# A change to a kernel

A Trainium2 kernel in Tile. Each change is traced through the code before it is run; then its result is given, and at the end why.

## The inputs

From the reference program:

~~~python
kernel_name = 'mk_perceiver_d2_seqx_r4_4dc64f'
~~~

The reference program's inputs, by name, type and shape:

~~~text
x: float32 [16, 64, 256]
ctx_1024: float32 [16, 1601, 256]
L0_xattn_Wq: float32 [256, 256]
L0_xattn_bq: float32 [256]
L0_xattn_Wk: float32 [256, 256]
L0_xattn_bk: float32 [256]
L0_xattn_Wv: float32 [256, 256]
L0_xattn_bv: float32 [256]
L0_attn_in_proj_w: float32 [1024, 256]
L0_attn_in_proj_b: float32 [1024]
L0_attn_conv_w: float32 [512, 1, 4]
L0_attn_conv_b: float32 [512]
L0_attn_x_proj_w: float32 [48, 512]
L0_attn_dt_proj_w: float32 [512, 16]
L0_attn_dt_proj_b: float32 [512]
L0_attn_A_log: float32 [512, 16]
L0_attn_D_param: float32 [512]
L0_attn_out_proj_w: float32 [256, 512]
L0_attn_out_proj_b: float32 [256]
L0_ffn_W_fc: float32 [1024, 256]
L0_ffn_W_proj: float32 [256, 1024]
L1_xattn_Wq: float32 [256, 256]
L1_xattn_bq: float32 [256]
L1_xattn_Wk: float32 [256, 256]
L1_xattn_bk: float32 [256]
L1_xattn_Wv: float32 [256, 256]
L1_xattn_bv: float32 [256]
L1_xattn_Wo: float32 [256, 256]
L1_xattn_bo: float32 [256]
L1_attn_Wq: float32 [256, 256]
L1_attn_bq: float32 [256]
L1_attn_Wk: float32 [256, 256]
L1_attn_bk: float32 [256]
L1_attn_Wv: float32 [256, 256]
L1_attn_bv: float32 [256]
L1_attn_Wo: float32 [256, 256]
L1_attn_bo: float32 [256]
L1_attn_Wtq: float32 [2, 256]
L1_attn_btq: float32 [2]
L1_attn_Wfq: float32 [256, 2]
L1_attn_bfq: float32 [256]
L1_ffn_gate_w: float32 [256, 8]
L1_ffn_gate_b: float32 [8]
L1_ffn_w1: float32 [8, 256, 256]
L1_ffn_b1: float32 [8, 256]
L1_ffn_w2: float32 [8, 256, 256]
L1_ffn_b2: float32 [8, 256]
~~~

## The kernel

This version passes the check below. Parts that the changes do not touch are left out, as marked.

~~~python
import math
from contextlib import ExitStack
import numpy as np
import concourse.bass as bass
import concourse.tile as tile
from concourse import mybir
from concourse.masks import make_identity
from concourse._compat import with_exitstack
F32 = mybir.dt.float32
BF16 = mybir.dt.bfloat16
F32R = mybir.dt.float32r
AF = mybir.ActivationFunctionType
ALU = mybir.AluOpType
AX = mybir.AxisListType
PSUM = bass.MemoryType.PSUM
P = 128
B, L, D = 16, 64, 256
NT = B * L
KC = D // P
NQ = B // 4
LK = 1601
NKB = LK // P
KTAIL = LK - NKB * P
KCHUNKS = ((0, 4), (4, 7), (7, 10), (10, 13))
DIN = 512
NE = DIN // P
DST = 16
DTR = 16
DCONV = 4
DFF = 1024
NF = DFF // P
H, DH = 16, 16
NX = 8
EPS = 1e-5
NEG = -3.0e38
CX_BUFS, CT_BUFS = 9, 8
AFTER = {1: "f0 s0 b0", 3: "f1 s1 b1", 5: "f2 s2 b2", 7: "f3 s3 b3"}
LATER = (1,)
RANKS = {}
LATE = "l2 l3 m0 m1 m2 m3"
SPIKES_AT = (
# ... lines 42 to 54 left out
class Group:
    def __init__(self, xs, q0, nq):
        self.q0, self.tiles = q0, xs[q0 : q0 + nq]
        self.nt = 2 * nq
        self.nb = 2 * self.nt
        self.t = self.nb * L
        self.b0 = 4 * q0
    def x(self, i):
        return self.tiles[i // 2][:, i % 2, :]
    def x2(self, i):
        return self.tiles[i // 2]
@with_exitstack
def kernel_body(ctx: ExitStack, tc: tile.TileContext, a: dict, out: bass.AP):
    nc = tc.nc
    cpool = ctx.enter_context(tc.tile_pool(name="const", bufs=1))
    ln_pool = {}
    stp = ctx.enter_context(tc.tile_pool(name="stat", bufs=4))
    drp = ctx.enter_context(
        tc.tile_pool(name="dram", bufs=2, space=bass.MemoryType.DRAM)
    )
    psm = ctx.enter_context(tc.tile_pool(name="psm", bufs=2, space=PSUM))
    class Lane:
        def __init__(self, name, banks, pool, bufs):
            self.name, self.banks, self.pool, self.bufs = name, banks, pool, bufs
            self.turn = 0
        def mm(self, shape=(P, 512)):
            self.turn = (self.turn + 1) % len(self.banks)
            tag = self.banks[self.turn]
            return psm.tile(
                list(shape), F32, tag=tag, name="mm", bufs=1 if tag in "eg" else 2
            )
        def t2(self, shape=(P, 512), dt=F32):
            return self.pool.tile(
                list(shape), dt, tag="t2" + self.name, name="t2", bufs=self.bufs
            )
        def small(self, shape, tag, dt=F32):
            return stp.tile(list(shape), dt, tag=self.name + tag, name=tag, bufs=2)
    lane = [None]
    def mm(shape=(P, 512)):
        return lane[0].mm(shape)
    def t2(shape=(P, 512)):
        return lane[0].t2(shape)
    def small(shape, tag, dt=F32):
        return lane[0].small(shape, tag, dt)
    def behind(ins, first):
        tc.add_manual_dep(
            ins.ins, first.ins.name,
            mybir.DependencyInfo(
                mybir.DependencyClass.NoSync, mybir.DependencyReason.DATA
            ),
            reason="issue order",
        )
    last_load = [None]
    def dma(out, in_):
        ins = nc.sync.dma_start(out=out, in_=in_)
        if last_load[0] is not None:
            behind(ins, last_load[0])
        last_load[0] = ins
    ident = cpool.tile([P, P], F32, name="ident")
    make_identity(nc, ident)
    identb = cpool.tile([P, P], BF16, name="identb")
    nc.vector.tensor_copy(identb, ident)
    eye64 = cpool.tile([P, L], F32, name="eye64")
    nc.vector.tensor_add(eye64, ident[:, 0:L], ident[:, L:P])
    halves = cpool.tile([P, P], F32, name="halves")
# ... lines 120 to 122 left out
    causal = cpool.tile([P, L], F32, name="causal")
    nc.gpsimd.memset(causal, 1.0)
    for r in range(2):
        nc.gpsimd.affine_select(
            out=causal[r * L : (r + 1) * L, :],
            in_=causal[r * L : (r + 1) * L, :],
            compare_op=ALU.is_ge,
            fill=0.0,
            base=0,
            pattern=[[-1, L]],
            channel_multiplier=1,
        )
    cneg = cpool.tile([P, 8, L], BF16, name="cneg")
    nc.vector.tensor_scalar(
        cneg, causal.unsqueeze(1).to_broadcast([P, 8, L]), -1.0, -NEG, ALU.add, ALU.mult
    )
    hsel = cpool.tile([P, 4], F32, name="hsel")
    nc.vector.tensor_reduce(
        hsel,
        ident.rearrange("p (q s d) -> p s q d", s=4, d=DH // 2),
        AX.XY,
        ALU.add,
    )
    edesc = cpool.tile([P, NX], F32, name="edesc")
    for e in range(NX):
        nc.gpsimd.memset(edesc[:, e : e + 1], float(NX - e))
    halfs = cpool.tile([P, 2], F32, name="halfs")
    nc.gpsimd.memset(halfs[:, 0:1], -0.5)
    nc.gpsimd.memset(halfs[:, 1:2], 0.5)
    lpb = cpool.tile([P, len(LOG1P_ROOTS)], F32, name="lpb")
    for k, (re, _) in enumerate(LOG1P_ROOTS):
        nc.gpsimd.memset(lpb[:, k : k + 1], -LOG1P_K * re)
    xs = [cpool.tile([P, 2, D], F32, name=f"x{q}") for q in range(NQ)]
    def load_x(q):
        dma(out=xs[q], in_=a["x"].rearrange("(q i p) d -> q p i d", q=NQ, p=P)[q])
    def load(pool, name, shape, src):
        t = pool.tile(shape, F32, name=name)
        dma(out=t, in_=src)
        return t
    def load_w(pool, name):
        rows, cols = a[name].shape
        return load(
            pool, name, [P, rows // P, cols], a[name].rearrange("(c p) n -> p c n", p=P)
        )
    def load_parts(pool, name, stage, engine):
        rows, cols = a[name].shape
        shape = [P, rows // P, cols]
        dma(out=stage, in_=a[name].rearrange("(c p) n -> p c n", p=P))
        parts = [pool.tile(shape, F32R, name=f"{name}{k}") for k in range(2)]
        for c in range(shape[1]):
            for o in range(0, cols, 512):
                e = min(o + 512, cols)
                split(stage[:, c, o:e], *(t[:, c, o:e] for t in parts), engine)
        return parts
    def load_row(pool, name):
        n = a[name].shape[0]
        return load(pool, name, [P, n], a[name].partition_broadcast(P))
    turn = [0]
    def evac(dst, src):
        turn[0] = (turn[0] + 1) % 3
        if turn[0] < 2:
            nc.scalar.copy(dst, src)
        else:
            nc.vector.tensor_copy(dst, src)
    def power(out, v, e):
        e = halfs[:, 0:1] if e < 0 else halfs[:, 1:2]
        nc.gpsimd.tensor_tensor(out, v, e.to_broadcast(v.shape), ALU.pow)
    def split(src, hi, lo, engine):
        nc.scalar.copy(hi, src)
        engine.tensor_sub(lo, src, hi.bitcast(F32))
    def ht_tile(g, name):
        k = lane[0].name
        return ln_pool[k].tile(
            [P, KC, g.t], F32, tag=f"hT{k}", name=name, bufs=1 if k == "f" else 2
        )
    def layernorm(g, parts=False):
        h = ln_pool[lane[0].name].tile(
            [P, g.nt, D], F32, tag=f"lnh{lane[0].name}", name="h", bufs=1
        )
        hT = ht_tile(g, "hT")
        if parts:
            hT = [t.bitcast(F32R) for t in (hT, ht_tile(g, "hTlo"))]
        mv = small([P, g.nt, 2], "mv")
        for i in range(g.nt):
            st = small([P, 6], "bst")
            nc.vector.bn_stats(st, g.x(i))
            nc.vector.bn_aggr(mv[:, i, :], st)
        rstd = small([P, g.nt], "rstd")
        nc.gpsimd.tensor_scalar(rstd, mv[:, :, 1], EPS, None, ALU.add)
        power(rstd, rstd, -0.5)
        for i in range(g.nt):
            nc.vector.tensor_scalar(
                h[:, i, :], g.x(i), mv[:, i, 0:1], rstd[:, i : i + 1],
                ALU.subtract, ALU.mult,
            )
        for c0 in range(0, KC, 4 // g.nt):
            nk = 4 // g.nt
            pt = mm()
            for c in range(nk):
                for j in range(g.nt):
                    k = c * g.nt + j
                    nc.tensor.transpose(
                        pt[:, k * P : (k + 1) * P],
                        h[:, j, (c0 + c) * P : (c0 + c + 1) * P],
                        ident,
                    )
            if parts:
                split(
                    pt, *(t[:, c0 : c0 + nk, :].rearrange("p c t -> p (c t)") for t in hT),
                    nc.vector,
                )
            else:
                evac(hT[:, c0 : c0 + nk, :].rearrange("p c t -> p (c t)"), pt)
        return h, hT
    def add_row(g, row):
        for t in g.tiles:
            nc.gpsimd.tensor_add(t, t, rows(row, 2))
    def proj_T(w, src, oc, ps=None, first=None):
        nk = w.shape[1]
        if ps is None:
            ps = mm([P, src.shape[-1]])
        for kc in range(nk):
            ins = nc.tensor.matmul(
                ps, w[:, kc, oc * P : (oc + 1) * P], src[:, kc, :],
                start=(kc == 0), stop=(kc == nk - 1),
            )
            if first is not None:
                behind(ins, first)
        return ps
    def proj_parts(w, src, oc, ps):
        nk = w[0].shape[1]
        for kc in range(nk):
            for n, (u, v) in enumerate(((0, 0), (0, 1), (1, 0))):
                nc.tensor.matmul(
                    ps, w[u][:, kc, oc * P : (oc + 1) * P], src[v][:, kc, :],
                    start=(kc == 0 and n == 0), stop=(kc == nk - 1 and n == 2),
                )
        return ps
    def proj_tok(srcT, w, i):
        nk = w.shape[1]
        ps = mm([P, 2, D])
        for j in range(2):
            for kc in range(nk):
                nc.tensor.matmul(
                    ps[:, j, :],
                    srcT[:, kc, (i + j) * P : (i + j + 1) * P],
# ... lines 269 to 273 left out
    def rows(t, n):
        return t.unsqueeze(1).to_broadcast([P, n, t.shape[-1]])
    blocks = [(j, P if j < NKB else KTAIL) for j in range(NKB + 1)]
    def l0_cross_weights(wp):
        w = {}
        w["wqT"] = load_w(wp, "L0_xattn_WqT")
        w["wkT"] = load_w(wp, "L0_xattn_WkT")
        w["bq"] = load(wp, "L0_xattn_bq", [P, KC], a["L0_xattn_bq"])
        w["bk"] = w["wkT"][:, :, D : D + 1]
        return w
    def l0_cross_prep(wp, w):
        w["qk"] = wp.tile([P, KC, D + 1], F32, name="wqk")
# ... lines 286 to 293 left out
        ps = mm([P, 3])
# ... lines 295 to 305 left out
        w["qkb"] = wp.tile([P, 3], F32, name="qkb")
        nc.vector.tensor_copy(w["qkb"], ps)
    def l0_cross(gs, wp, cp0, cp, wide, then):
        query, w = {}, {}
        def queries(g):
            h, hT = layernorm(g)
            add_row(g, w["bv"])
            qkT = wide.tile([P, KC, g.t], F32, tag="qkT", name="qkT", bufs=2)
            ps = mm([P, KC, g.t])
            for c in range(KC):
                proj_T(w["qk"], hT, c, ps[:, c, :])
                nc.scalar.activation(
                    qkT[:, c, :], ps[:, c, :], AF.Identity, bias=w["qkb"][:, c : c + 1]
                )
            ps = mm([P, g.nt])
            for i in range(g.nt):
                for kc in range(KC):
                    nc.tensor.matmul(
                        ps[:, i : i + 1], hT[:, kc, i * P : (i + 1) * P],
                        w["qk"][:, kc, D : D + 1],
                        start=(kc == 0), stop=(kc == KC - 1),
# ... lines 327 to 333 left out
        def width(q):
            return sum(n for _, n in blocks[slice(*KCHUNKS[q])])
        def load_transposed(k):
            ctr = {}
            for q in range(nch):
                j0, wd = KCHUNKS[q][0], width(q)
                for r in range(2):
                    t = cp.tile([P, KC, 512], F32, tag="cT", name="cT", bufs=CT_BUFS)
# ... lines 342 to 349 left out
        def load_keys(k, cp, bufs, chunks=range(len(KCHUNKS))):
            nat = {}
            for q in chunks:
                j0, j1 = KCHUNKS[q]
                jf = min(j1, NKB)
                for r in range(2):
                    c = cp.tile([P, 4, D], F32, tag="cx", name="cx", bufs=bufs)
# ... lines 357 to 367 left out
        def transposed(nat, q, r):
            j0, j1 = KCHUNKS[q]
            wd = width(q)
            t = cp0.tile([P, KC, 512], F32, tag="cT", name="cT", bufs=6)
            for kc in range(KC):
                pt = psm.tile([P, 512], F32, tag=("ht", "da")[r], name="ct")
# ... lines 374 to 379 left out
                if kc == r:
                    nc.scalar.copy(t[:, kc, :wd], pt[:, :wd])
                else:
                    nc.vector.tensor_copy(t[:, kc, :wd], pt[:, :wd])
            return t
        def scores(k, ctr, nat=None):
            g, i, qkT, qb = query[k]
            pr = wide.tile([P, LK], F32, tag="pr", name="pr", bufs=2)
# ... lines 388 to 415 left out
        def values(k, nat, pr, rs):
            g, i = query[k][:2]
            o_ps = psm.tile([P, D], F32, tag="e", name="o", bufs=1)
            for q in range(nch):
# ... lines 420 to 425 left out
                prT = wide.tile([P, 4, P], F32, tag="prT", name="prT", bufs=2)
# ... lines 427 to 445 left out
            f_ps = mm([P, D])
            for kc in range(KC):
                nc.tensor.matmul(
                    f_ps, oT[:, kc, :], w["wv"][:, kc, :],
                    start=(kc == 0), stop=(kc == KC - 1),
                )
            nc.vector.tensor_add(g.x(i), g.x(i), f_ps)
        last = 2 * NQ - 1
        nat = {0: load_keys(0, cp0, 8, (0,))}
        w |= l0_cross_weights(wp)
        nat[0] |= load_keys(0, cp0, 8, (1, 2, 3))
        l0_cross_prep(wp, w)
        w["wv"] = load_w(wp, "L0_xattn_Wv")
        w["bv"] = load_row(wp, "L0_xattn_bv")
        queries(gs[0])
        ctr = load_transposed(1)
        then(-1)
        ready = scores(0, {}, nat[0])
        for k in range(last + 1):
            coming = None
            if k in LATER:
                values(k, nat.pop(k), *ready)
            if k < last:
                coming = scores(k + 1, ctr)
                if k == 0:
                    nat[k + 1] = load_keys(k + 1, cp, CX_BUFS)
                    then(-2)
                if k + 1 < last:
                    ctr = load_transposed(k + 2)
                if k > 0:
                    nat[k + 1] = load_keys(k + 1, cp, CX_BUFS)
            if k not in LATER:
                values(k, nat.pop(k), *ready)
            if k % 2 == 0 and k < last - 1:
                queries(gs[k // 2 + 1])
            ready = coming
            then(k)
    def l0_ssm_weights(wp):
        n = "L0_attn_"
        w = {}
        w["in_w"] = load_w(wp, n + "in_proj_wT")
        w["in_b"] = load(wp, "in_b", [P, 2 * NE], a[n + "in_proj_b"])
        w["conv_w"] = load(wp, "conv_w", [P, NE, DCONV], a[n + "conv_w"])
        w["conv_b"] = load(wp, "conv_b", [P, NE], a[n + "conv_b"])
        w["xp_w"] = load_w(wp, n + "x_proj_wT")
        w["dt_w"] = load(wp, "dt_w", [DTR, DIN], a[n + "dt_proj_wT"])
        w["dt_b"] = load(wp, "dt_b", [P, NE], a[n + "dt_proj_b"])
        w["A_log"] = load(wp, "A_log", [P, NE, DST], a[n + "A_log"])
        w["D"] = load(wp, "D", [P, NE], a[n + "D_param"])
        w["out_w"] = load_w(wp, n + "out_proj_wT")
        w["out_b"] = load_row(wp, n + "out_proj_b")
        return w
    def l0_ssm_prep(wp, w):
        w["am"] = wp.tile([P, NE, DST], F32, name="am")
        nc.scalar.activation(w["am"], w["A_log"], AF.Exp)
        nc.vector.tensor_scalar(w["am"], w["am"], -1.0, None, ALU.mult)
        for k in ("conv_w", "conv_b"):
            nc.vector.tensor_scalar(w[k], w[k], 0.5, None, ALU.mult)
        cb = wp.tile([P, NE], F32, name="cb")
        nc.vector.tensor_mul(cb, w["conv_w"][:, :, DCONV - 1], w["in_b"][:, :NE])
        nc.vector.tensor_add(w["conv_b"], w["conv_b"], cb)
        w["res_b"] = wp.tile([P, NE], F32, name="res_b")
        nc.vector.tensor_scalar(w["res_b"], w["in_b"][:, NE:], 0.5, None, ALU.mult)
        w["xpad"] = []
        for k in range(2):
            xp = wp.tile([P, 4, L + DCONV - 1], F32, name=f"xpad{k}")
            nc.gpsimd.memset(xp[:, :, 0 : DCONV - 1], 0.0)
            w["xpad"].append(xp)
    def l0_ssm_front(g, w, sp):
        h, hT = layernorm(g)
        add_row(g, w["out_b"])
        st = {"hT": hT}
        u = sp.tile([P, NE, g.t], F32, tag="u", name="u", bufs=2)
        delta = sp.tile([P, NE, g.t], F32, tag="delta", name="delta", bufs=2)
        st |= {"u": u, "delta": delta}
        for c0 in range(0, NE, 2):
            ps = mm([P, 2, g.t])
            cv = t2([P, 2, g.nb, L])
            for k in range(2):
                c = c0 + k
                proj_T(w["in_w"], hT, c, ps[:, k, :])
                xp = w["xpad"][k]
                pk = ps[:, k, :].rearrange("p (b l) -> p b l", l=L)
                nc.scalar.activation(
                    xp[:, :, DCONV - 1 :], pk, AF.Identity, bias=w["in_b"][:, c : c + 1]
                )
                nc.scalar.activation(
                    cv[:, k], pk, AF.Identity, scale=w["conv_w"][:, c, DCONV - 1 :],
                    bias=w["conv_b"][:, c : c + 1],
                )
                for j in range(DCONV - 1):
                    nc.vector.scalar_tensor_tensor(
                        cv[:, k], xp[:, :, j : j + L], w["conv_w"][:, c, j : j + 1],
                        cv[:, k], ALU.mult, ALU.add,
                    )
            cvf = cv.rearrange("p c b l -> p c (b l)")
            th = t2([P, 2, g.t])
            nc.scalar.activation(th, cvf, AF.Tanh)
            nc.vector.scalar_tensor_tensor(
                u[:, c0 : c0 + 2, :], th, 1.0, cvf, ALU.add, ALU.mult
            )
        ps = mm([P, g.t])
        for kc in range(NE):
            nc.tensor.matmul(
                ps[0:96, :], w["xp_w"][:, kc, :], u[:, kc, :],
                start=(kc == 0), stop=(kc == NE - 1),
            )
        dbl = sp.tile([96, g.t], F32, tag="dbl", name="dbl", bufs=2)
        nc.scalar.copy(dbl, ps[0:96, :])
        b_rows = drp.tile([DST, g.t], F32, tag="b_rows", name="b_rows")
        nc.sync.dma_start(out=b_rows, in_=dbl[32 : 32 + DST, :])
        ct_ps = mm([P, g.nt, DST])
        for i in range(g.nt):
            nc.tensor.transpose(
                ct_ps[:, i, :], dbl[64 : 64 + DST, i * P : (i + 1) * P],
                ident[64 : 64 + DST, 64 : 64 + DST],
            )
        ct = sp.tile([P, g.nt, DST], F32, tag="ct", name="ct", bufs=2)
        nc.vector.tensor_copy(ct, ct_ps)
        st |= {"b_rows": b_rows, "ct": ct}
        ud = sp.tile([P, NE, g.t], F32, tag="ud", name="ud", bufs=1)
        st["ud"] = ud
        parts = []
        for c0 in range(0, NE, 2):
            ps = mm([P, 2, g.t])
            rl, e = t2([P, 2, g.t]), t2([P, 2, g.t])
            for k in range(2):
                c = c0 + k
                nc.tensor.matmul(
                    ps[:, k, :], w["dt_w"][:, c * P : (c + 1) * P], dbl[0:DTR, :],
                    start=True, stop=True,
                )
                bias = w["dt_b"][:, c : c + 1]
                nc.scalar.activation(rl[:, k, :], ps[:, k, :], AF.Relu, bias=bias)
                nc.scalar.activation(e[:, k, :], ps[:, k, :], AF.Abs, bias=bias)
            parts.append((c0, rl, e))
        for c0, rl, e in parts:
            nc.scalar.activation(e, e, AF.Exp, scale=-1.0)
            acc = delta[:, c0 : c0 + 2, :]
            for k, (_, im) in enumerate(LOG1P_ROOTS):
                s = sp.tile([P, 2, g.t], F32, tag="sq", name="sq", bufs=2)
                nc.scalar.activation(
                    s, e, AF.Square, scale=LOG1P_K, bias=lpb[:, k : k + 1]
                )
                nc.vector.scalar_tensor_tensor(
                    acc, s, (LOG1P_K * im) ** 2, acc if k else e, ALU.add, ALU.mult
                )
            nc.gpsimd.tensor_add(acc, acc, rl)
            for c in (c0, c0 + 1):
                nc.scalar.activation(
                    ud[:, c, :], u[:, c, :], AF.Identity, scale=w["D"][:, c : c + 1]
                )
            nc.gpsimd.tensor_mul(u[:, c0 : c0 + 2, :], u[:, c0 : c0 + 2, :], acc)
        return st
    def l0_ssm_scan(g, w, sp, st):
        u, delta, ct = st["u"], st["delta"], st["ct"]
        yk = sp.tile([P, g.nt, DIN], F32, tag="yk", name="yk", bufs=1)
        st["yk"] = yk
        da_t = [psm.tile([P, 2, g.nb, L], F32, tag="da", name="da") for _ in range(2)]
        for t in da_t:
            nc.vector.memset(t[:, :, :, 0:1], 0.0)
        for i in range(g.nt):
            pt = psm.tile([P, NE, P], F32, tag="ht", name="ud")
            for c in range(NE):
                nc.tensor.transpose(
                    pt[:, c, :], st["ud"][:, c, i * P : (i + 1) * P], ident
                )
            nc.scalar.copy(yk[:, i, :], pt.rearrange("p c d -> p (c d)"))
        for n in range(DST):
            if n % 2 == 0:
                bn = sp.tile([P, 2, g.t], F32, tag="bn", name="bn", bufs=2)
                nc.sync.dma_start(
                    out=bn, in_=st["b_rows"][n : n + 2].partition_broadcast(P)
                )
            hs = []
            for c0 in range(0, NE, 2):
                da = da_t[c0 // 2]
                for k in range(2):
                    nc.scalar.activation(
                        da[:, k, :, 1:],
                        delta[:, c0 + k, :].rearrange("p (b l) -> p b l", l=L)[:, :, 1:],
                        AF.Exp, scale=w["am"][:, c0 + k, n : n + 1],
                    )
                db = sp.tile([P, 2, g.t], F32, tag="db", name="db", bufs=3)
# ... lines 630 to 633 left out
                hc = sp.tile([P, 2, g.t], F32, tag="hs", name="hs", bufs=4)
# ... lines 635 to 639 left out
            for i in range(g.nt):
                pt = psm.tile([P, NE, P], F32, tag="ht", name="ht")
                for c in range(NE):
                    tr = nc.tensor.transpose(
                        pt[:, c, :], hs[c // 2][:, c % 2, i * P : (i + 1) * P], ident
# ... lines 645 to 651 left out
    def l0_ssm_back(g, w, st):
        u, yk = st["u"], st["yk"]
        for c0 in range(0, NE, 2):
            ps = mm([P, 2, g.t])
            th, gh = t2([P, 2, g.t]), t2([P, 2, g.t])
            for k in range(2):
                c = c0 + k
                proj_T(w["in_w"], st["hT"], NE + c, ps[:, k, :], first=st["late"])
                bias = w["res_b"][:, c : c + 1]
                nc.scalar.activation(th[:, k], ps[:, k], AF.Tanh, scale=0.5, bias=bias)
# ... lines 662 to 674 left out
    def l0_ffn(g, w, gp):
        h, hT = layernorm(g, parts=True)
        f = gp.tile([P, NF, g.t], F32, tag="big" + lane[0].name, name="f")
        nk = 512 // g.t
        for oc in range(0, NF, nk):
            ps = mm([P, nk, g.t])
            for k in range(nk):
                proj_parts(w["fc"], hT, oc + k, ps[:, k, :])
            t = t2([P, nk, g.t])
            nc.scalar.activation(t, ps, AF.Relu)
            nc.gpsimd.tensor_mul(f[:, oc : oc + nk, :], t, t)
        for i in range(0, g.nt, 2):
            ps = proj_tok(f, w["proj"], i)
# ... lines 688 to 694 left out
    def l1_cross_prep(w, wp):
        ps = mm([P, D])
        for c in range(KC):
            nc.tensor.matmul(
                ps, w["bv"][:, c : c + 1].to_broadcast([P, P]), w["wo"][:, c, :],
                start=(c == 0), stop=(c == KC - 1),
            )
        nc.vector.tensor_add(w["bo"], w["bo"], ps)
# ... lines 703 to 718 left out
    def l1_cross_keys(g, w, gp):
# ... lines 720 to 725 left out
        big = gp.tile(
# ... lines 727 to 742 left out
        for b0 in range(0, g.nb, 4):
            ps = mm([P, 4, H // 2, DH])
            for b in range(4):
                tok = slice((b0 + b) * L, (b0 + b + 1) * L)
                for kc in range(KC):
                    for s in range(2):
                        nc.tensor.matmul(
                            ps[s * L : (s + 1) * L, b], cT[:, kc, tok], wv[:, kc, s],
                            start=(kc == 0), stop=(kc == KC - 1),
                        )
# ... lines 753 to 756 left out
    def l1_cross(g, w, gp, kv):
        ke, vb = kv
        h, hT = layernorm(g)
        add_row(g, w["bo"])
        qT = rope(w, "q", hT)
        for i in range(g.nt):
            s_all = []
# ... lines 764 to 782 left out
            for s_ps in s_all:
# ... lines 784 to 793 left out
                pT = gp.tile([P, 4, P], F32, tag="pT" + lane[0].name, name="pT", bufs=2)
# ... lines 795 to 826 left out
    def l1_self_prep(w, wp):
        w["wrep"] = wp.tile([P, KC, 2, L], F32, name="wrep")
        nc.vector.tensor_copy(
            w["wrep"], w["wtq"].unsqueeze(3).to_broadcast([P, KC, 2, L])
        )
        w["f3"] = w["fq"]
        nc.vector.scalar_tensor_tensor(
            w["f3"], w["fq"], 0.1, w["bo3"], ALU.mult, ALU.add
        )
    def l1_self(g, w, gp):
        h, hT = layernorm(g)
        big = gp.tile([P, 9 * g.t], F32, tag="big" + lane[0].name, name="sa")
        used = [0]
        spots = {}
        def gt(shape, name, spot=None):
            n = math.prod(shape[1:])
            if spot is None:
                spots[name] = used[0]
                used[0] += n
            o = spots[spot or name]
            letters = "abcd"[: len(shape) - 1]
            return big[:, o : o + n].rearrange(
                f"p ({' '.join(letters)}) -> p {' '.join(letters)}",
                **dict(zip(letters, shape[1:])),
            )
        qpj = t2([P, 2, g.nt, L])
        for m in range(2):
            ps = mm([P, g.nt * L])
            for kc in range(KC):
                for r in range(2):
                    nc.tensor.matmul(
                        ps[r * L : (r + 1) * L, :],
                        w["wrep"][:, kc, m, :],
                        hT[:, kc, :].rearrange("p (i r k) -> p r i k", r=2, k=L)[:, r],
                        start=(kc == 0), stop=(kc == KC - 1),
                    )
# ... lines 863 to 886 left out
        def batch_sum(src, tag):
            s = small([P, g.nt], tag)
            nc.vector.tensor_reduce(s, src, AX.X, ALU.add)
            ps = mm([P, g.nt])
            nc.tensor.matmul(ps, halves, s, start=True, stop=True)
            return ps
# ... lines 893 to 935 left out
        for c in range(KC):
            nc.scalar.activation(
                qT[:, c, :], proj_T(w["wq"], hT, c), AF.Identity, bias=w["bq"][:, c : c + 1]
            )
            nc.scalar.activation(
                kT[:, c, :], proj_T(w["wk"], hT, c), AF.Identity, bias=w["bk"][:, c : c + 1]
            )
        for i in range(0, g.nt, 2):
            nc.vector.tensor_add(
                v[:, i : i + 2, :], proj_tok(hT, w["wv"], i), rows(w["bv"], 2)
            )
        s_ps = mm(bshp)
        for i in range(g.nt):
            for c in range(KC):
                for r in range(2):
                    tok = slice((2 * i + r) * L, (2 * i + r + 1) * L)
                    nc.tensor.matmul(
                        s_ps[r * L : (r + 1) * L, i, :], qT[:, c, tok], kT[:, c, tok],
                        start=(c == 0), stop=(c == KC - 1),
                    )
# ... lines 956 to 978 left out
        nc.scalar.copy(pbT, pt)
        cxT = gt([P, KC, g.t], "cxT", "qT2")
        nk = 512 // g.t
        for c0 in range(0, KC, nk):
            ps = mm([P, nk, g.t])
            for c in range(nk):
                for i in range(g.nt):
                    nc.tensor.matmul(
                        ps[:, c, i * P : (i + 1) * P],
                        v[:, i, (c0 + c) * P : (c0 + c + 1) * P], pbT[:, i, :],
                        start=True, stop=True,
                    )
            evac(cxT[:, c0 : c0 + nk, :], ps)
        for i in range(0, g.nt, 2):
            nc.gpsimd.tensor_add(g.x2(i), g.x2(i), h[:, i : i + 2, :])
        for i in range(g.nt):
            ps = mm([P, D])
            for c in range(KC):
                nc.tensor.matmul(
                    ps, cxT[:, c, i * P : (i + 1) * P], w["wo"][:, c, :],
                    start=(c == 0), stop=False,
                )
            nc.tensor.matmul(ps, r3T[:, i, :], w["f3"], start=False, stop=True)
            nc.vector.tensor_add(g.x(i), g.x(i), ps)
    def l1_moe(g, w, mp):
        h, hT = layernorm(g, parts=True)
        shp = [P, g.nt, NX]
        g_ps = mm(shp)
        for i in range(g.nt):
            for kc in range(KC):
                for n, (u, v) in enumerate(((0, 0), (0, 1), (1, 0))):
                    nc.tensor.matmul(
                        g_ps[:, i, :], hT[u][:, kc, i * P : (i + 1) * P],
                        w["gate_w"][v][:, kc, :],
                        start=(kc == 0 and n == 0), stop=(kc == KC - 1 and n == 2),
                    )
        s = small(shp, "gs")
        nc.vector.tensor_add(s, g_ps, rows(w["gate_b"], g.nt))
        ed = edesc.unsqueeze(1).to_broadcast(shp)
        def first_best(src, tag):
            m = small([P, g.nt], "m" + tag)
            nc.vector.tensor_reduce(m, src, AX.X, ALU.max)
            oh = small(shp, "oh" + tag)
            nc.vector.tensor_tensor(
                oh, src, m.unsqueeze(2).to_broadcast(shp), ALU.is_equal
            )
            nc.vector.tensor_mul(oh, oh, ed)
            nc.vector.tensor_reduce(m, oh, AX.X, ALU.max)
            nc.vector.tensor_tensor(
                oh, ed, m.unsqueeze(2).to_broadcast(shp), ALU.is_equal
            )
            return oh
        oh1 = first_best(s, "1")
        s2 = small(shp, "s2")
        nc.vector.scalar_tensor_tensor(s2, oh1, NEG, s, ALU.mult, ALU.add)
        oh2 = first_best(s2, "2")
        comb = small(shp, "comb")
        nc.vector.tensor_add(comb, oh1, oh2)
        nc.vector.tensor_mul(comb, comb, s)
        cbT = mp.tile([NX, g.nt, P], F32, tag="cbT", name="cbT", bufs=1)
        pt = mm([P, g.nt, P])
        for j in range(g.nt):
            nc.tensor.transpose(pt[:NX, j, :], comb[:, j, :], ident)
        nc.scalar.copy(cbT, pt[:NX])
        for i in range(0, g.nt, 2):
            ps = mm([P, 2, D])
            for j in range(2):
                nc.tensor.matmul(
                    ps[:, j, :], cbT[:, i + j, :], w["b2"], start=True, stop=True
                )
            nc.vector.tensor_add(g.x2(i), g.x2(i), ps)
        for e in range(NX):
            he = mp.tile([P, KC, g.t], F32, tag="he", name="he", bufs=2)
            hp = [
                mp.tile([P, KC, g.t], F32R, tag=f"he{k}", name="hp", bufs=2)
                for k in range(2)
            ]
            ps = mm([P, KC, g.t])
            for oc in range(KC):
                proj_parts(w["w1"][e], hT, oc, ps[:, oc, :])
                nc.scalar.activation(
                    he[:, oc, :], ps[:, oc, :], AF.Relu,
                    bias=w["b1"][:, e * KC + oc : e * KC + oc + 1],
                )
            split(he, *hp, nc.gpsimd)
            for i in range(0, g.nt, 2):
                ps = mm([P, 2, D])
                for j in range(2):
                    tok = slice((i + j) * P, (i + j + 1) * P)
                    for kc in range(KC):
                        for n, (u, v) in enumerate(((0, 0), (0, 1), (1, 0))):
                            nc.tensor.matmul(
                                ps[:, j, :], hp[u][:, kc, tok], w["w2"][e][v][:, kc, :],
                                start=(kc == 0 and n == 0), stop=(kc == KC - 1 and n == 2),
                            )
                for j in range(2):
                    nc.vector.scalar_tensor_tensor(
                        g.x(i + j), ps[:, j, :], comb[:, i + j, e : e + 1],
                        g.x(i + j), ALU.mult, ALU.add,
                    )
        for k, t in enumerate(g.tiles):
            dma(
                out=out.rearrange("(q i p) d -> q p i d", q=NQ, p=P)[g.q0 + k], in_=t
            )
    def late_weights(gp):
        late = ctx.enter_context(tc.tile_pool(name="late", bufs=1, reuse_waits="tile", side="right"))
        stage = gp.tile([P, KC, DFF], F32, tag="big0", name="stage")
        wf = {
            "fc": load_parts(late, "L0_ffn_W_fcT", stage, nc.gpsimd),
            "proj": load_w(late, "L0_ffn_W_projT"),
        }
        n = "L1_xattn_"
        wc = {k: load_w(late, f"{n}W{k[1:]}T") for k in ("wq", "wk", "wv", "wo")}
        wc |= {k: load(late, n + k, [P, KC], a[n + k]) for k in ("bq", "bk", "bv")}
        wc["bo"] = load_row(late, n + "bo")
        wc |= {k: load(late, k, [P, L], a["rope_" + k]) for k in ("cos", "sin")}
        l1_cross_prep(wc, late)
        n = "L1_attn_"
        wa = {k: load_w(late, f"{n}W{k[1]}T") for k in ("wq", "wk", "wv", "wo")}
        wa |= {k: load(late, n + k, [P, KC], a[n + k]) for k in ("bq", "bk")}
        wa["bv"] = load_row(late, n + "bv")
        wa["wtq"] = load_w(late, n + "WtqT")
        wa["btq"] = load_row(late, n + "btq")
        wa["fq"] = late.tile([3, D], F32, name="fq")
        dma(out=wa["fq"][0:2, :], in_=a[n + "WfqT"])
        dma(out=wa["fq"][2:3, :], in_=a[n + "bfq"])
        wa["bo3"] = gp.tile([P, D], F32, tag="t20", name="bo3", bufs=3)[0:3]
        nc.gpsimd.memset(wa["bo3"], 0.0)
        dma(out=wa["bo3"][2:3, :], in_=a[n + "bo"])
        l1_self_prep(wa, late)
        return wf, wc, wa
    gq = [Group(xs, q, 1) for q in range(NQ)]
    left = ExitStack()
    w0 = left.enter_context(tc.tile_pool(name="w0", bufs=1))
    right = ExitStack()
    wxp = right.enter_context(tc.tile_pool(name="wx", bufs=1, side="right"))
    cp = right.enter_context(tc.tile_pool(name="cx", bufs=1, side="right"))
    wide = right.enter_context(tc.tile_pool(name="wide", bufs=2, side="right"))
    first = ExitStack()
    cp0 = first.enter_context(tc.tile_pool(name="cx0", bufs=1))
    front = Lane("f", ("f",), wide, 2)
    ln_pool["f"] = wide
    lane[0] = front
    load_x(0)
    st = {}
    def rank(step):
        if step in RANKS:
            tc.cur_priority = RANKS[step] * 1000
    late = {}
    def then(k):
        if k == -1:
            for q in range(1, NQ):
                load_x(q)
        elif k == -2:
            late["ws"] = ws = l0_ssm_weights(w0)
            l0_ssm_prep(w0, ws)
        elif k == 1:
            first.close()
            late["sp"] = sp = left.enter_context(tc.tile_pool(name="ssm", bufs=1, reuse_waits="tile"))
            late["before"] = Lane("p", ("g",), sp, 4)
            late["after"] = Lane("a", ("ht",), sp, 2)
            ln_pool["p"] = sp
        if k == 2 * NQ - 1:
            right.close()
            gp = ctx.enter_context(tc.tile_pool(name="grp", bufs=1, reuse_waits="tile", side="right"))
            late["gp"] = gp
            late["w"] = late_weights(gp)
        for step in AFTER.get(k, "").split():
            rank(step)
            q = int(step[1])
            ws, sp = late["ws"], late["sp"]
            if step[0] == "f":
                lane[0] = late["before"]
                st[q] = l0_ssm_front(gq[q], ws, sp)
            elif step[0] == "s":
                l0_ssm_scan(gq[q], ws, sp, st[q])
            else:
                lane[0] = late["after"]
                l0_ssm_back(gq[q], ws, st[q])
        lane[0] = front
    l0_cross(gq, wxp, cp0, cp, wide, then)
    gp = late["gp"]
    wf, wc, wa = late["w"]
    ln_pool["0"] = ln_pool["1"] = gp
    lanes = [Lane("0", ("f",), gp, 3), Lane("1", ("e", "g"), gp, 3)]
    def layers(q):
        lane[0] = lanes[q % 2]
        l0_ffn(gq[q], wf, gp)
        kv = l1_cross_keys(gq[q], wc, gp)
        l1_cross(gq[q], wc, gp, kv)
        l1_self(gq[q], wa, gp)
    for q in range(2):
        rank(f"l{q}")
        layers(q)
    left.close()
    moe = ctx.enter_context(tc.tile_pool(name="moe", bufs=1, reuse_waits="tile"))
    ln_pool["m"] = moe
    n = "L1_ffn_"
    wm = {
        "gate_w": load_parts(
            moe, n + "gate_w", moe.tile([P, KC, NX], F32, name="gate_w"), nc.vector
        ),
        "gate_b": load_row(moe, n + "gate_b"),
        "b1": load(moe, "b1", [P, NX * KC], a[n + "b1"]),
        "b2": load(moe, "b2", [NX, D], a[n + "b2"]),
    }
    w1, w2 = (a[n + k].rearrange("e (c p) n -> p e c n", p=P) for k in ("w1", "w2"))
    for n in ("w1", "w2"):
        wm[n] = [
            [moe.tile([P, KC, D], F32R, name=f"{n}{e}{k}") for k in range(2)]
            for e in range(NX)
        ]
    for e in range(NX):
        for n, w in (("w1", w1), ("w2", w2)):
            stage = moe.tile([P, KC, D], F32, tag="he", name="stage", bufs=2)
            dma(out=stage, in_=w[:, e])
            split(
                *(t.rearrange("p c n -> p (c n)") for t in (stage, *wm[n][e])),
                nc.vector,
            )
    last = Lane("m", ("ht", "da"), moe, 4)
    for step in LATE.split():
        q = int(step[1])
        rank(step)
        if step[0] == "l":
            layers(q)
        else:
            lane[0] = last
            l1_moe(gq[q], wm, moe)
def _columns(v):
    v = v.reshape((v.shape[0] // P, P) + v.shape[1:])
    return v.swapaxes(0, 1)
def _arrange(i):
    ctx = i["ctx_1024"]
    n = {"x": i["x"].reshape(NT, D), "ctx": ctx}
    perm = np.concatenate(
        [np.arange(NKB * P).reshape(P, NKB).T.reshape(-1), np.arange(NKB * P, LK)]
    )
    n["ctxT"] = ctx[:, perm, :].transpose(0, 2, 1)
    n["c64T"] = ctx[:, :L, :].reshape(NT, D).T
    n["L0_xattn_Wv"] = i["L0_xattn_Wv"]
    n["L0_xattn_WqT"] = i["L0_xattn_Wq"].T
    n["L0_xattn_WkT"] = np.concatenate(
        [i["L0_xattn_Wk"].T, i["L0_xattn_bk"].reshape(D, 1)], axis=1
    )
    n["L0_xattn_bv"] = i["L0_xattn_bv"]
    for k in ("L0_xattn_bq", "L0_attn_in_proj_b", "L0_attn_conv_b",
              "L0_attn_dt_proj_b", "L0_attn_A_log", "L0_attn_D_param",
              "L1_attn_bq", "L1_attn_bk", "L1_xattn_bv"):
        n[k] = _columns(i[k])
    n["L0_attn_conv_w"] = _columns(i["L0_attn_conv_w"].reshape(DIN, DCONV))
    for k in ("L0_attn_in_proj_w", "L0_attn_dt_proj_w", "L0_attn_out_proj_w",
              "L0_ffn_W_fc", "L0_ffn_W_proj", "L1_xattn_Wv",
              "L1_xattn_Wo", "L1_attn_Wq", "L1_attn_Wk", "L1_attn_Wv", "L1_attn_Wo",
              "L1_attn_Wtq", "L1_attn_Wfq"):
        n[k + "T"] = i[k].T
    xp = i["L0_attn_x_proj_w"]
    dt, bb, cc = xp[:DTR], xp[DTR : DTR + DST], xp[DTR + DST :]
    n["L0_attn_x_proj_wT"] = np.concatenate([dt, dt, bb, bb, cc, cc], axis=0).T
    half = DH // 2
    perm = np.arange(D).reshape(4, 4, 2, half).transpose(0, 2, 1, 3).reshape(-1)
    for k in ("q", "k"):
        n[f"L1_xattn_W{k}T"] = i["L1_xattn_W" + k].T[:, perm]
        n[f"L1_xattn_b{k}"] = _columns(i["L1_xattn_b" + k][perm])
    for k in ("L0_attn_out_proj_b", "L1_xattn_bo",
              "L1_attn_bv", "L1_attn_btq", "L1_ffn_gate_w", "L1_ffn_gate_b", "L1_ffn_w1",
              "L1_ffn_w2", "L1_ffn_b2"):
        n[k] = i[k]
    for k in ("L1_attn_bfq", "L1_attn_bo"):
        n[k] = i[k].reshape(1, D)
    n["L1_ffn_b1"] = _columns(i["L1_ffn_b1"].reshape(NX * D))
    inv = np.float32(1.0) / np.float32(10000.0) ** (
        np.arange(half, dtype=np.float32) / np.float32(half)
    )
    ang = np.arange(L).astype(np.float32)[None, :] * inv[np.arange(P) % half][:, None]
    sign = np.where(np.arange(P) // (4 * half) % 2 == 0, -1.0, 1.0).astype(np.float32)[:, None]
    cos = np.cos(ang).astype(np.float32)
    sin = np.sin(ang).astype(np.float32) * sign
    n["rope_cos"], n["rope_sin"] = cos, sin
    return {k: np.ascontiguousarray(v) for k, v in n.items()}
def kernel(**inputs):
    import concourse.bacc as bacc
    from concourse.bass_utils import run_bass_kernel_spmd
    given = _arrange({k: np.asarray(v) for k, v in inputs.items()})
    nc = bacc.Bacc("TRN2", target_bir_lowering=False, num_devices=1)
    arrays, aps = {}, {}
    for name, v in given.items():
        arrays[f"in_{name}"] = v
        aps[name] = nc.dram_tensor(
            f"in_{name}", v.shape, mybir.dt.from_np(v.dtype), kind="ExternalInput"
        ).ap()
    out = nc.dram_tensor("out_0", (NT, D), F32, kind="ExternalOutput").ap()
    with tile.TileContext(nc, schedule_with_timeline_sim=True) as tc:
# ... lines 1272 to 1275 left out
~~~

## The check

Each version is built for the chip and then run in the instruction-level simulator with its race detector on. The run must end, and the outputs must be finite and agree with the reference within bounds. A version can fail by a data race, a semaphore race, a deadlock, NaN or inf, wrong values, a read of memory that it has not written, or a refusal by the build. The simulator fills memory that was never written with NaN and refuses most reads of bytes that still belong to an earlier tile. Tile gives a tile its slot at its first write; tiles of one tag take their slots in the order in which the code first writes them, while other ready work may be reordered; a deadlock over slots is found when the kernel is built.

## Change 1, to the kernel above

~~~diff
--- before.py
+++ after.py
@@ -192,8 +192,10 @@
         engine.tensor_sub(lo, src, hi.bitcast(F32))
     def ht_tile(g, name):
         k = lane[0].name
-        return ln_pool[k].tile(
-            [P, KC, g.t], F32, tag=f"hT{k}", name=name, bufs=1 if k == "f" else 2
+        if k == "p":
+            k += str(g.q0 % 2)
+        return ln_pool[k[0]].tile(
+            [P, KC, g.t], F32, tag=f"hT{k}", name=name, bufs=2 if k in "01m" else 1
         )
     def layernorm(g, parts=False):
         h = ln_pool[lane[0].name].tile(
@@ -515,8 +517,9 @@
         h, hT = layernorm(g)
         add_row(g, w["out_b"])
         st = {"hT": hT}
-        u = sp.tile([P, NE, g.t], F32, tag="u", name="u", bufs=2)
-        delta = sp.tile([P, NE, g.t], F32, tag="delta", name="delta", bufs=2)
+        par = g.q0 % 2
+        u = sp.tile([P, NE, g.t], F32, tag=f"u{par}", name="u", bufs=1)
+        delta = sp.tile([P, NE, g.t], F32, tag=f"delta{par}", name="delta", bufs=1)
         st |= {"u": u, "delta": delta}
         for c0 in range(0, NE, 2):
             ps = mm([P, 2, g.t])
@@ -550,7 +553,7 @@
                 ps[0:96, :], w["xp_w"][:, kc, :], u[:, kc, :],
                 start=(kc == 0), stop=(kc == NE - 1),
             )
-        dbl = sp.tile([96, g.t], F32, tag="dbl", name="dbl", bufs=2)
+        dbl = sp.tile([96, g.t], F32, tag=f"dbl{par}", name="dbl", bufs=1)
         nc.scalar.copy(dbl, ps[0:96, :])
         b_rows = drp.tile([DST, g.t], F32, tag="b_rows", name="b_rows")
         nc.sync.dma_start(out=b_rows, in_=dbl[32 : 32 + DST, :])
@@ -1048,14 +1051,10 @@
                 )
             nc.vector.tensor_add(g.x2(i), g.x2(i), ps)
         for e in range(NX):
-            he = mp.tile([P, KC, g.t], F32, tag="he", name="he", bufs=2)
-            hp = [
-                mp.tile([P, KC, g.t], F32R, tag=f"he{k}", name="hp", bufs=2)
-                for k in range(2)
-            ]
+            he, *hp = w["h"][e % 2]
             ps = mm([P, KC, g.t])
             for oc in range(KC):
-                proj_parts(w["w1"][e], hT, oc, ps[:, oc, :])
+                proj_parts(w["experts"][e][0], hT, oc, ps[:, oc, :])
                 nc.scalar.activation(
                     he[:, oc, :], ps[:, oc, :], AF.Relu,
                     bias=w["b1"][:, e * KC + oc : e * KC + oc + 1],
@@ -1068,7 +1067,7 @@
                     for kc in range(KC):
                         for n, (u, v) in enumerate(((0, 0), (0, 1), (1, 0))):
                             nc.tensor.matmul(
-                                ps[:, j, :], hp[u][:, kc, tok], w["w2"][e][v][:, kc, :],
+                                ps[:, j, :], hp[u][:, kc, tok], w["experts"][e][1][v][:, kc, :],
                                 start=(kc == 0 and n == 0), stop=(kc == KC - 1 and n == 2),
                             )
                 for j in range(2):
@@ -1173,6 +1172,10 @@
     left.close()
     moe = ctx.enter_context(tc.tile_pool(name="moe", bufs=1, reuse_waits="tile"))
     ln_pool["m"] = moe
+    experts = {
+        e: [[moe.tile([P, KC, D], F32R, name=f"w{j}{e}{k}") for k in range(2)] for j in range(2)]
+        for e in (6, 7)
+    }
     n = "L1_ffn_"
     wm = {
         "gate_w": load_parts(
@@ -1183,19 +1186,26 @@
         "b2": load(moe, "b2", [NX, D], a[n + "b2"]),
     }
     w1, w2 = (a[n + k].rearrange("e (c p) n -> p e c n", p=P) for k in ("w1", "w2"))
-    for n in ("w1", "w2"):
-        wm[n] = [
-            [moe.tile([P, KC, D], F32R, name=f"{n}{e}{k}") for k in range(2)]
-            for e in range(NX)
+    wm["h"] = [
+        [
+            moe.tile([P, KC, 2 * P], F32R if j else F32, name=f"he{k}{j}")
+            for j in range(3)
         ]
+        for k in range(2)
+    ]
+    experts |= {
+        e: [[moe.tile([P, KC, D], F32R, name=f"w{j}{e}{k}") for k in range(2)] for j in range(2)]
+        for e in range(6)
+    }
     for e in range(NX):
-        for n, w in (("w1", w1), ("w2", w2)):
-            stage = moe.tile([P, KC, D], F32, tag="he", name="stage", bufs=2)
+        for j, w in enumerate((w1, w2)):
+            stage = wm["h"][j][0]
             dma(out=stage, in_=w[:, e])
             split(
-                *(t.rearrange("p c n -> p (c n)") for t in (stage, *wm[n][e])),
+                *(t.rearrange("p c n -> p (c n)") for t in (stage, *experts[e][j])),
                 nc.vector,
             )
+    wm["experts"] = experts
     last = Lane("m", ("ht", "da"), moe, 4)
     for step in LATE.split():
         q = int(step[1])
~~~

### Trace

1. The diff, hunk by hunk.
 - `ht_tile`: for lane "p" the tag `hTp` with two buffers becomes `hTp0`/`hTp1` with one each. The pool is looked up by `k[0]`.
 - `l0_ssm_front`: tags `u` and `delta` become `u{par}` and `delta{par}`, one buffer each, with `par = g.q0 % 2`.
 - Same function: `dbl` becomes `dbl{par}`, one buffer.
 - `l1_moe`: the rotating tiles `he`, `he0`, `he1` are replaced by fixed tiles `w["h"][e % 2]`. Expert weights are read from `w["experts"][e][0]` and `[e][1]`.
 - Main body: experts 6 and 7 are created first in pool `moe`, then the small weights, then `wm["h"]`, then experts 0 to 5. The staging tile becomes `wm["h"][j][0]`.
 - No PSUM tag changes, and no hand-written semaphore exists in these parts.

2. `ht_tile` by lane. For "f", `"f" in "01m"` is false, so bufs is 1, as before. For "0", "1" and "m" the test is true and bufs is 2. For "p", `k` becomes "p0" or "p1". Is "p0" a substring of "01m"? It is not, so bufs is 1. `ln_pool[k[0]]` is then `ln_pool["p"]`, set at `ln_pool["p"] = sp`. For a one-letter name `k[0]` is the name itself, so `ln_pool["f"]`, `["0"]`, `["1"]` and `["m"]` resolve as before.

3. Could one buffer starve a call that takes two tiles? `layernorm(g, parts=True)` calls `ht_tile` twice, for `hT` and `hTlo`. It is called from `l0_ffn` (lanes "0", "1") and `l1_moe` (lane "m"). All three keep two buffers. `l0_ssm_front` calls `layernorm(g)` without parts and takes one tile.

4. Parity of the groups. `gq = [Group(xs, q, 1) for q in range(NQ)]` gives q0 = 0, 1, 2, 3, so `par` is 0, 1, 0, 1. Every group has nt = 2, nb = 4, t = 256.
 - f0 takes `u0`, `delta0`, `dbl0`, `hTp0`; f1 takes the `1` set.
 - f2 takes the `0` set and its first writes need group 0's tiles released. Their last readers are in s0 and b0, traced after k = 1, while f2 is traced after k = 5.
 - f3 likewise waits for group 1.
 Can a reader of group 0 depend on f2? All of its readers come earlier in the code and take nothing from f2. The old two-slot rotation also asked group q + 2 to wait for group q. No cycle follows.

5. Bytes of the SSM pool. `u`: two slots of 4·256·4 = 4096 bytes against two tags of 4096. `delta` is the same. `dbl`: two of 1024. `hTp`: two of 2048. The totals are unchanged.

6. Does anything reach these tiles by tag? `st |= {"u": u, "delta": delta}` and `st = {"hT": hT}` pass tile objects. `l0_ssm_scan` takes `st["u"], st["delta"]`, and `l0_ssm_back` takes `st["hT"]`. The left-out lines of those two functions are unchanged. `par` is defined before `u`, and `dbl` reads it in the same function.

7. Names in pool `moe`. The experts are `w{j}{e}{k}`, from `w060` through `w151`: 8 × 2 × 2 = 32 distinct names. The h tiles are `he00, he01, he02, he10, he11, he12`. Others are `gate_w`, `L1_ffn_gate_w0/1`, `L1_ffn_gate_b`, `b1`, `b2`, and tags `lnhm`, `hTm`, `cbT`. Is there a collision that would put two live weights in one single-buffer slot? No two strings are equal. Here `k` and `e` each have one digit, so the concatenation is unambiguous.

8. Bytes of `moe`. The experts are 32 × 2·256·4 = 65536 both ways. The old rotation was 3 tags × 2 × 2048 = 12288, and the six h tiles at `[P, KC, 2 * P]` are 6 × 2048 = 12288. The growth is zero.

9. Shapes and dtypes. `moe.tile([P, KC, 2 * P], F32R if j else F32, ...)` gives F32 for j = 0 and F32R for j = 1 and 2. `he, *hp = w["h"][e % 2]` therefore gives an F32 `he` and two F32R parts, [128, 2, 256], equal to `[P, KC, g.t]`. `split(he, *hp, nc.gpsimd)` receives four arguments; its copy is on ScalarE and its subtraction on GpSimd, all in SBUF. The stage is [128, 2, 256] F32 and matches `w[:, e]`.

10. Indexing of the experts. `experts[e]` is a list over j of lists over k. The load writes `experts[e][j]` with j = 0 from `w1` and j = 1 from `w2`. The reader `proj_parts(w["experts"][e][0], ...)` takes hi and lo of w1, and `w["experts"][e][1][v][:, kc, :]` takes w2. Are entries 6 and 7 crossed because they are created first? The dictionary is keyed by e, and the load loop `for e in range(NX)` writes all eight keys. First trip: `w000`, `w001`, `w100`, `w101`. Trip 3: `w030` and so on. Last trip: `w070`, `w071`, `w170`, `w171`. `experts |=` adds keys 0 to 5 only. `wm["experts"] = experts` comes before `l1_moe` is first called.

11. Name shadowing. In the load loop `w` is now the second loop variable and `j` the first. `w1` and `w2` are bound above it. The comprehensions' `j`, `e`, `k` are local to them. `n` stays "L1_ffn_" while `wm` is built. Nothing later reads `n` or `w` expecting the old values: `layers` uses `wf, wc, wa`.

12. Reuse of the staging tiles. For e = 0: DMA into `he00`, split to `w000/w001`; DMA into `he10`, split to `w100/w101`. For e = 1 the DMA overwrites `he00` after ScalarE and VectorE read it. Is that write-after-read ordered? Formerly a new tile in the slot waited for a release; now the same tile is overwritten, and the framework traces WAR on one tile and emits the semaphores. The `behind` chain in `dma` is only issue order, which the Trainium skill's DMA page says is not completion; here the order rests on the traced dependency instead.

13. Reuse in `l1_moe`. Group m0, e = 0 writes `he00` by ScalarE after the last stage reader (e = 7). The split writes `he01`, `he02`, read by TensorE. e = 2 writes the same set: `he` after both readers of the old split, `hp` after the matmuls of e = 0. e = 7 uses set 1, and m1's e = 0 uses set 0 again, after m0's e = 6. Program order is the order wanted, and every pair is an explicit access to the same tile. Each byte read is written first: both `oc` halves of `he`, then all of `hp`.

14. New addresses. `moe` opens after `left.close()` over the old left pools, with `reuse_waits="tile"`. Creating experts 6 and 7 first shifts which old tiles they cover. Could a weight's first write wait on something that waits on the weight? The old occupants belong to `w0`, `cx0` and the SSM pool, whose accessors are all traced by b3, and none reads a `moe` tile. The load chain can be held by a late release, but `bn` and `b_rows` are plain `nc.sync.dma_start` without a dependency on it. Any such wait ends.

15. PSUM. `last = Lane("m", ("ht", "da"), moe, 4)` is unchanged, as are the `mm` calls in `l1_moe`; start and stop flags are the same, so accumulation groups are unaffected.

16. Weighing. The tag splits keep the slot pattern, the sizes agree in bytes, and the indices of experts agree on both sides. The arithmetic is unchanged. The riskiest new access is the repeated overwrite of `wm["h"][j][0]` by DMA and then by `l1_moe`; the traced WAR on one tile closes it. A smaller remaining risk is the new placement in `moe` over old tiles. The forecast is a pass.

Verdict before the run: it passes the check (chance of passing: 89 in 100).

### Result

The version passed the check.

## Why change 1 passed

A near version deadlocked:

~~~text
DeadlockException: Deadlock detected!
Tile he0_4881 (needed by I-5990, InstTensorCopy from kernel.py::191) is waiting for a slot of tag 'he0' (without tag= or offset=, a tile's tag is its name) of pool 'moe' (bufs=1); all of that tag's slots are held by he0_4880.
Tile he1_4884 (needed by I-6022, InstTensorCopy from kernel.py::191) is waiting for a slot of tag 'he1' (without tag= or offset=, a tile's tag is its name) of pool 'moe' (bufs=1); all of that tag's slots are held by he1_4883.
Tile mm_6103 (needed by I-6104, InstMatmult from kernel.py::258) is waiting for a slot of tag 'da' of pool 'psm' (bufs=2); all of that tag's slots are held by mm_6039, mm_6071.
[cut]
~~~

From that version to this one:

~~~diff
--- before.py
+++ after.py
@@ -1188,5 +1188,9 @@
     w1, w2 = (a[n + k].rearrange("e (c p) n -> p e c n", p=P) for k in ("w1", "w2"))
     wm["h"] = [
-        [moe.tile([P, KC, 256], t, name=f"he{k}") for t in (F32, F32R, F32R)] for k in range(2)
+        [
+            moe.tile([P, KC, 2 * P], F32R if j else F32, name=f"he{k}{j}")
+            for j in range(3)
+        ]
+        for k in range(2)
     ]
     experts |= {
~~~

The place most easily broken is the naming of the six fixed tiles in `wm["h"]`. They take no `tag=`, and the message states the rule: "without tag= or offset=, a tile's tag is its name". In a pool with `bufs=1`, two tiles of one name that have no `tag=`, `offset=` or `bufs=` of their own compete for one slot. Here `name=f"he{k}{j}"` gives `he00` to `he02` and `he10` to `he12`, so each tile has its own slot.

The near version's `name=f"he{k}"` gave all three tiles of a set one tag. The message shows `he0_4881`, needed by I-5990 at `kernel.py::191`, waiting while `he0_4880` held the only slot; `he1_4884` waited on `he1_4883` in the same way. The holder is likely the F32 `he`, written first as the stage, and the waiter likely `hi` in `split`. Then `engine.tensor_sub(lo, src, hi.bitcast(F32))` must still read the holder as `src`, but needs `hi` first. The slot can never come free. The wait for `da` is likely a consequence, since the ScalarE activations that empty those banks write into `he`, and so stall behind the blocked `split` that must still read it.

Staging and all expert trips then reuse the same tile objects in program order, under dependencies that the framework tracks.

On a chip. No chip run of this version is shown, and a pass in the simulator leaves that open.

The trace in hindsight. Step 7 decided it: it listed the six h names, asked whether a shared name would put two live tiles in one single-buffer slot, and found no equal strings. Step 4 is wrong in one detail: the last readers of `dbl0` are in f0, not in s0 or b0, which leaves its conclusion standing. The counts hold on recounting: 32 × 2048 = 65536 bytes for the experts, and 6 × 2048 = 12288 for the h tiles, equal to the old three tags of two. Step 14 ended on "Any such wait ends" without tracing the releases, some of whose accessors stand in left-out lines of `l0_ssm_scan` and `l0_ssm_back`. The pass settles that doubt for the build, and the doubt about write-after-read on the reused tiles (steps 12 and 13) for the simulator only.

To carry over. When rotating tiles are replaced by long-lived tiles without a `tag=` in a `bufs=1` pool, expand the name string for every loop index and check that no two tiles live together share a name.
